# A change to a kernel

A Trainium2 kernel in raw Bass. Each change is traced through the code before it is run; then its result is given, and at the end why.

## The inputs

From the reference program:

~~~python
kernel_name = 'mk_prb_d1_jaxref_r8_3b51a7'
_drawn_inputs = setup_inputs
def setup_inputs(seed: int=0):
    np.random.seed(seed)
    _w = jnp.asarray
    def _L0_attn_setup():
        import jax, jax.numpy as jnp
        import numpy as np
        B, S, D, H = (2, 256, 256, 16)
        HD = D // H
        key = jax.random.key(seed)
        ks = jax.random.split(key, 5)
        scale = 0.02
        return {'hidden_states': jax.random.normal(ks[0], (B, S, D), dtype=jnp.float32), 'Wqkv_w': jax.random.normal(ks[1], (3 * D, D), dtype=jnp.float32) * scale, 'Wqkv_b': jax.random.normal(ks[2], (3 * D,), dtype=jnp.float32) * scale, 'out_w': jax.random.normal(ks[3], (D, D), dtype=jnp.float32) * scale, 'out_b': jax.random.normal(ks[4], (D,), dtype=jnp.float32) * scale}
    _L0_attn_in = _L0_attn_setup()
    def _L0_ffn_setup():
        import jax, jax.numpy as jnp
        import numpy as np
        CAP_FACTOR = 1.25
        MIN_CAPACITY = 4
        def _capacity(num_tokens, num_experts):
            cap = int(np.floor(CAP_FACTOR * num_tokens / num_experts))
            cap += cap % 2
            return max(cap, MIN_CAPACITY)
        key = jax.random.key(seed)
        k1, k2, k3, k4 = jax.random.split(key, 4)
        B, S, H, I, E = (4, 256, 256, 1024, 8)
        inputs = jax.random.normal(k1, (B, S, H), dtype=jnp.float32)
        gate_weight = jax.random.normal(k2, (E, H), dtype=jnp.float32) * np.sqrt(0.1 / H)
        wi = jax.random.normal(k3, (E, H, I), dtype=jnp.float32) * np.sqrt(0.1 / H)
        wo = jax.random.normal(k4, (E, I, H), dtype=jnp.float32) * np.sqrt(0.1 / I)
        return {'inputs': inputs, 'gate_weight': gate_weight, 'wi': wi, 'wo': wo}
    _L0_ffn_in = _L0_ffn_setup()
    _d = {'L0_attn_hidden_states': _L0_attn_in['hidden_states'], 'L0_attn_Wqkv_w': _L0_attn_in['Wqkv_w'], 'L0_attn_Wqkv_b': _L0_attn_in['Wqkv_b'], 'L0_attn_out_w': _L0_attn_in['out_w'], 'L0_attn_out_b': _L0_attn_in['out_b'], 'L0_ffn_gate_weight': _L0_ffn_in['gate_weight'], 'L0_ffn_wi': _L0_ffn_in['wi'], 'L0_ffn_wo': _L0_ffn_in['wo']}
    _x0 = _d['L0_attn_hidden_states']
    _d['L0_attn_hidden_states'] = jax.random.normal(jax.random.fold_in(jax.random.key(seed), 1), (4, 512, 256), dtype=_x0.dtype)
    del _x0
    return _d
def setup_inputs(seed=0):
    import zlib
    import numpy as np
    out = dict(_drawn_inputs(seed))
    spreads = {}
    factors = {'L0_attn_Wqkv_w': 8.0,
     'L0_attn_Wqkv_b': 7.451,
     'L0_attn_out_w': 5.837,
     'L0_attn_out_b': 12.34,
     'L0_ffn_gate_weight': 5.624,
     'L0_ffn_wi': 5.288,
     'L0_ffn_wo': 5.146}
    for name, (base, spread) in spreads.items():
        noise = np.random.default_rng([zlib.crc32(name.encode()), seed]).standard_normal(out[name].shape)
        drawn = base * np.exp(spread * noise) if base else spread * noise
        out[name] = jnp.asarray(drawn.astype(out[name].dtype))
    for name, factor in factors.items():
        out[name] = (out[name] * factor).astype(out[name].dtype)
    return out
~~~

## The kernel

This version passes the check below. Parts that the changes do not touch are left out, as marked.

~~~python
from contextlib import ExitStack
import concourse.bass as bass
from concourse import mybir
F32 = mybir.dt.float32
F32R = mybir.dt.float32r
BF16 = mybir.dt.bfloat16
I32 = mybir.dt.int32
ALU = mybir.AluOpType
ACT = mybir.ActivationFunctionType
AX_X = mybir.AxisListType.X
P = 128
HIGH, LOW = 0, 1
# ... lines 13 to 18 left out
def transformer_block(nc, x_in, wqkv_in, bqkv_in, wo_in, bo_in, gate_in, wi_in, wout_in, out):
    B, S, D = x_in.shape
    T = B * S
    NT = T // P
    TB = S // P
    KT = D // P
    H = 16
    HD = D // H
# ... lines 27 to 29 left out
    FT = FF // P
    HALF = FT // 2
# ... lines 32 to 34 left out
    NTERM = len(Q_TERMS)
    MAX_ROW = NTERM * HD
    ROWS = MAX_ROW + 2
    HALF_ROWS = P // 2
    HG = 4
    HP = HG // 2
    BP = H // 2
    GROUPS = B * H // HG
    PAIRS = GROUPS // 2
    GPB = H // HG
    ROW_TILES = [(r, min(P, CAP - r)) for r in range(0, CAP, P)]
    VG = D + E
    QK_TILES = 2 * KT
    RING = 8
    ROUTE_TILES = (NT // 2, NT)
# ... lines 50 to 59 stand in the diff
    WEIGHTS_BEHIND = (9, 10, 12, 13)
    GATHER_AT = (1, 5, 9, 12)
    COMBINE_AT = (3, 7, 11, 13)
    assert S == 4 * P and D == 2 * P and FT == 8 and len(ROW_TILES) == 3 and GPB == 4 and HG * HD * 2 == P
    ctx = ExitStack()
    with ctx:
        def sem(name):
            return ctx.enter_context(nc.semaphore(name))
        base = (nc.sbuf_base + 31) // 32 * 32
        ARENA = 206 * 1024
        ctx.enter_context(nc.sbuf_tensor("arena", [P, ARENA // 4], F32))
        cursor = [0]
        def place(name, shape, dtype, at=None):
            size = 2 if dtype == BF16 else 4
# ... lines 74 to 84 left out
        acc = new("acc", [P, NT, D], F32)
        xn = new("xn", [P, NT, D], F32)
# ... lines 87 to 91 left out
        xT_h, at = place("xT_h", [P, B, KT, S], F32R, r_stack)
        xT_l, at = place("xT_l", [P, B, KT, S], F32R, at)
# ... lines 94 to 107 left out
        w_rows = new("w_rows", [P, 3 * KT, D], F32)
        woT = place("woT", [P, KT, D], F32, r_weights + 2 * KT * (2 * D + VG) * 4)[0]
# ... lines 110 to 130 left out
        gate_rows = place("gate_rows", [E, D], F32, cursor[0])[0]
        xdT_h = new("xdT_h", [P, KT, CAP], F32R)
        xdT_l = new("xdT_l", [P, KT, CAP], F32R)
        wo_rows = new("wo_rows", [P, KT, D], F32)
# ... lines 135 to 142 left out
        ident = new("ident", [P, P], F32)
        ones_r = new("ones_r", [2, S], F32)
        earlier = new("earlier", [P, P], BF16)
# ... lines 146 to 156 left out
        mv = new("mv", [P, B, TB, 2], F32)
        vare = new("vare", [P, B, TB], F32)
        rstd = new("rstd", [P, B, TB], F32)
# ... lines 160 to 164 left out
        c_c = new("c_c", [P, NT], F32)
        c_d = new("c_d", [P, NT], F32)
        keep = new("keep", [P, NT], F32)
        weight = new("weight", [P, NT], F32)
        dump_i = new("dump_i", [P, NT], I32)
        t_a = new("t_a", [P, NT, E], F32)
        t_b = new("t_b", [P, NT, E], F32)
        warm = new("warm", [P, 1], F32)
        dump = new("dump", [P, NT], F32)
        to_slot = new("to_slot", [P, NT], I32)
        from_slot = new("from_slot", [P, NT], I32)
        y_tok = xn
        ps = ctx.enter_context(nc.psum_tensor("ps", [P, 8, 512], F32))
        parts_d = nc.dram_tensor("parts_scratch", [B, 2, 2, D, S], F32).ap()
# ... lines 179 to 184 stand in the diff
        s_wT, s_wTh, s_wTl = sem("s_wT"), sem("s_wTh"), sem("s_wTl")
        s_xT, s_xTh, s_xTl = sem("s_xT"), sem("s_xTh"), sem("s_xTl")
        s_v, s_vg = sem("s_v"), sem("s_vg")
        s_mask, s_count, s_countb = sem("s_mask"), sem("s_count"), sem("s_countb")
        s_route, s_exp8, s_oneh, s_rank = sem("s_route"), sem("s_exp8"), sem("s_oneh"), sem("s_rank")
        s_index = sem("s_index")
        d_scatter, s_pad = sem("d_scatter"), sem("s_pad")
        s_bvb, s_bvp, s_bias, s_xb = sem("s_bvb"), sem("s_bvp"), sem("s_bias"), sem("s_xb")
        s_qk, s_hi, s_lo = sem("s_qk"), sem("s_hi"), sem("s_lo")
        d_parts = [sem(f"d_parts{n}") for n in range(RING)]
        d_raw = [sem(f"d_raw{k}") for k in range(4)]
        w_hi = [sem(f"w_hi{k}") for k in range(4)]
        w_lo = [sem(f"w_lo{k}") for k in range(4)]
        s_yhalf = sem("s_yhalf")
        s_xdT0, s_xdh0, s_xdl0 = sem("s_xdT0"), sem("s_xdh0"), sem("s_xdl0")
        d_xd, s_xdT, s_xdh, s_xdl = [sem(f"d_xd{n}") for n in range(4)], sem("s_xdT"), sem("s_xdh"), sem("s_xdl")
        s_h, s_gelu, s_gh, s_gl = sem("s_h"), sem("s_gelu"), sem("s_gh"), sem("s_gl")
        s_y, s_yT, s_yb, s_yr, d_y = sem("s_y"), sem("s_yT"), sem("s_yb"), sem("s_yr"), sem("d_y")
        d_gather = [sem(f"d_gather{b}") for b in range(B)]
        s_wy, s_comb = sem("s_wy"), sem("s_comb")
        d_stack = [sem(f"d_stack{n}") for n in range(4)]
        d_ones = [sem("d_ones0"), sem("d_ones1")]
        s_vz, s_vslot = sem("s_vz"), sem("s_vslot")
        s_smax, s_red, s_mhi, s_msplit = sem("s_smax"), sem("s_red"), sem("s_mhi"), sem("s_msplit")
        s_mT, s_mev = sem("s_mT"), sem("s_mev")
        d_mrow = [sem("d_mrow0"), sem("d_mrow1")]
        s_st, s_exp, s_pv = sem("s_st"), sem("s_exp"), sem("s_pv")
        s_pt, s_rs, s_ctx = sem("s_pt"), sem("s_rs"), sem("s_ctx")
        s_cT, s_cTh, s_cTl, s_prj = sem("s_cT"), sem("s_cTh"), sem("s_cTl"), sem("s_prj")
        s_last_pt, s_last_rs = sem("s_last_pt"), sem("s_last_rs")
        s_last_ctx, s_last_cT = sem("s_last_ctx"), sem("s_last_cT")
        s_last_op, s_last_acc = sem("s_last_op"), sem("s_last_acc")
        s_woh, s_wol = sem("s_woh"), sem("s_wol")
        s_op, s_acc, d_out = sem("s_op"), sem("s_acc"), sem("d_out")
# ... lines 219 to 223 left out
        x_tiles = x_in.rearrange("b (t p) d -> b p t d", p=P)
# ... lines 225 to 227 left out
        N_QK = B * QK_TILES
# ... lines 229 to 258 left out
        def wait_used(eng, k, e):
            if k < 2:
                eng.wait_ge(s_h, HALF * e + 2 * (k + 1))
            else:
                eng.wait_ge(s_yhalf if k == 2 else s_y, e + 1)
        def rows_sem(e):
            return d_xd[e if e < 2 else 2 + e % 2]
        def load_rows(eng, e):
            rows = xd[e % 2]
            if e == 2:
                eng.wait_ge(s_xdT0, KT)
            elif after(e, 2):
                eng.wait_ge(s_xdT, e - 2)
            eng.dma_start(rows[:, 0:2, :], xd_d[bass.ds(e * CAP, 2 * P), :].rearrange("(t p) d -> p t d", p=P)
# ... lines 273 to 284 stand in the diff
            def load_piece(k, e):
                if after(e, 0):
                    sp.wait_ge(w_lo[k], e)
                if k < 2:
                    src = wi_flat[:, bass.ds(e * KT, KT), (k % 2) * HALF * P:(k % 2 + 1) * HALF * P]
                else:
                    src = wout_flat[:, bass.ds(e * FT + (k % 2) * HALF, HALF), :]
                sp.dma_start(piece(k, raw_wi, raw_wo), src).then_inc(d_raw[k], 16)
            def store_rows(e):
                sp.wait_ge(s_yr, 2 * e + 2)
                sp.dma_start(yd_d[bass.ds(e * CAP, 2 * P), :].rearrange("(t p) d -> p t d", p=P), y_rows[:, 0:2, :]
                             ).then_inc(d_y, 16)
                sp.dma_start(yd_d[bass.ds(e * CAP + 2 * P, CAP - 2 * P), :], y_rows[0:CAP - 2 * P, 2, :]).then_inc(d_y, 16)
            sp.wait_ge(d_zero, 16)
            for k in range(4):
                load_piece(k, 0)
            for n in range(N_QK):
                b, m = divmod(n, QK_TILES)
                sp.wait_ge(s_lo, n + 1)
                if n == RING:
                    sp.wait_ge(d_scatter, 16 * NT)
                    load_rows(sp, 0)
                    sp.wait_ge(rows_sem(0), 32)
                dst = parts_d[b, m // KT].rearrange("c (m p) s -> p c m s", p=P)[:, :, m % KT, :]
                sp.dma_start(dst, parts[:, n % RING, :, :].bitcast(F32)).then_inc(d_parts[n % RING], 16)
                if n in WEIGHTS_BEHIND:
                    load_piece(WEIGHTS_BEHIND.index(n), 1)
            def expert(e):
                if before(e, E - 2):
                    load_rows(sp, e + 2)
# ... lines 315 to 324 left out
            def load_max(g):
                sp.wait_ge(s_mev, g + 1)
                for pr in range(HP):
                    for half in range(2):
                        row = half * HALF_ROWS + MAX_ROW
                        dst = stack[row:row + 2, g // GPB % 2, 0, first_pair(g) + 2 * pr, :].rearrange("r (i t) -> r i t", t=P)
                        at = 2 * TB * (HP * half + pr)
                        sp.dma_start(dst.bitcast(F32), mrow[at:at + 2 * TB, g % 2, :].bitcast(F32)).then_inc(d_mrow[g % 2], 16)
            load_max(0)
            store_rows(E - 1)
            for g in range(1, GROUPS):
                load_max(g)
                if g % GPB == 3 and g > GPB:
                    b = g // GPB - 1
                    sp.wait_ge(s_acc, 4 * b + 4)
                    sp.dma_start(out_tiles[b], acc[:, b * TB:(b + 1) * TB, :]).then_inc(d_out, 16)
            for half in range(2):
                t = slice(2 * half, 2 * half + 2)
                sp.wait_ge(s_last_acc, 1 + half)
                sp.dma_start(out_tiles[B - 1][:, t, :], acc[:, (B - 1) * TB:, :][:, t, :]).then_inc(d_out, 16)
            sp.wait_ge(d_out, 16 * (B + 1))
        @block.gpsimd
        def _(pool):
            pool.memset(ident[:], 0.0).then_inc(s_pool, 1)
# ... lines 349 to 351 left out
            pool.affine_select(out=ident[:], in_=ident[:], compare_op=ALU.not_equal, fill=1.0, base=0,
# ... lines 353 to 359 left out
                pool.memset(descend[:, e:e + 1], float(E - e)).then_inc(s_const, 1)
                pool.memset(starts[:, e:e + 1], float(e * CAP)).then_inc(s_const, 1)
            pool.iota(m_i[:], [[1, NT * E]], base=0, channel_multiplier=-1).then_inc(s_const, 1)
            pool.iota(dump_i[:], [[P, NT]], base=SLOTS, channel_multiplier=1).then_inc(s_const, 1)
            pool.wait_ge(s_const, 3 + 2 * E + 2)
            pool.wait_ge(s_pool, 4)
            pool.memset(xd_even[CAP - 2 * P:P, 2, :], 0.0).then_inc(s_pad, 1)
            pool.wait_ge(s_pad, 1)
            pool.wait_ge(d_x[B - 1], 16)
            per = SLOTS // P
            pool.dma_start(xd_d[0:SLOTS, :].rearrange("(p r) d -> p r d", r=per),
                           zeros[:, :].unsqueeze(1).to_broadcast([P, per, D])).then_inc(d_zero, 16)
            def split_low(k, e):
# ... lines 373 to 378 stand in the diff
                    pool.wait_ge(s_index, 1)
                elif t == ROUTE_TILES[0]:
                    pool.wait_ge(s_index, 2)
                pool.indirect_dma_start(out=xd_d, out_offset=bass.IndirectOffsetOnAxis(ap=to_slot[:, t:t + 1], axis=0),
                                        in_=xn[:, t, :], in_offset=None).then_inc(d_scatter, 16)
            def split_output_weights():
                pool.wait_ge(s_bvp, 1)
                pool.tensor_copy(woT_h[:], woT[:]).then_inc(s_woh, 1)
                pool.wait_ge(s_woh, 1)
                pool.tensor_tensor(woT_l[:], woT[:], woT_h[:].bitcast(F32), ALU.subtract).then_inc(s_wol, 1)
                pool.wait_ge(s_wol, 1)
            pool.wait_ge(d_scatter, 16 * NT)
            pool.wait_ge(s_qk, N_QK)
# ... lines 392 to 396 left out
            def load_stack(p, sides=(0, 1)):
                b = p // 2
                for which in sides:
                    for r, part in enumerate((Q_TERMS, K_TERMS)[which]):
                        src = parts_d[b, which, part][p % 2 * P:(p % 2 + 1) * P, :].rearrange(
                            "(h m c) s -> h c m s", h=2, c=HD)
                        for half in range(2):
                            lo = half * HALF_ROWS
                            dst = stack[lo + r:lo + MAX_ROW:NTERM, b % 2, which, p % 2 * HG:(p % 2 + 1) * HG, :]
                            pool.dma_start(dst.bitcast(F32), src[half]).then_inc(d_stack[p % 4], 16)
# ... lines 407 to 416 left out
            def add_bias(b):
# ... lines 418 to 420 left out
                pool.tensor_tensor(acc[:, tiles, :], acc[:, tiles, :], bias[:, :].unsqueeze(1).to_broadcast([P, TB, D]),
                                   ALU.add).then_inc(s_xb, 1)
            def split_max(g):
# ... lines 424 to 430 left out
                pool.tensor_tensor(mpart[:, u, :, 1, :], maxima, mpart[:, u, :, 0, :].bitcast(F32), ALU.subtract
                                   ).then_inc(s_msplit, 1)
            def copy_v(g):
# ... lines 434 to 437 left out
                src = vg[:, b * TB:(b + 1) * TB, c // 2 * P:(c // 2 + 1) * P].rearrange("p t (j u c) -> p u t j c", u=2, c=HD)
                pool.tensor_copy(vslot[:, u, :, :, u * HD:(u + 1) * HD], src[:, u]).then_inc(s_vslot, 1)
            def normalise(g):
# ... lines 441 to 445 left out
                pool.tensor_tensor(ctx_sb[:, :, cols], turned[:, :, cols], rsum[:, u].unsqueeze(2).to_broadcast([P, S // 32, HD]),
                                   ALU.mult).then_inc(s_ctx, 1)
            def context_low(q):
                pool.wait_ge(s_cTh, q + 1)
                pool.tensor_tensor(ctxT_l[:], ctxT[:], ctxT_h[:].bitcast(F32), ALU.subtract).then_inc(s_cTl, 1)
# ... lines 451 to 477 left out
            def combine(b):
                tiles = slice(b * TB, (b + 1) * TB)
                pool.wait_ge(d_gather[b], 16 * TB)
                pool.tensor_tensor(y_tok[:, tiles, :], y_tok[:, tiles, :],
                                   weight[:, tiles].unsqueeze(2).to_broadcast([P, TB, D]), ALU.mult).then_inc(s_wy, 1)
                pool.wait_ge(s_wy, b + 1)
                pool.tensor_tensor(acc[:, tiles, :], acc[:, tiles, :], y_tok[:, tiles, :], ALU.add).then_inc(s_comb, 1)
            def accumulate(q, half):
# ... lines 486 to 490 left out
                tiles = acc[:, q // 2 * TB + 2 * half:q // 2 * TB + 2 * half + 2, :]
# ... lines 492 to 499 left out
            for g in range(GROUPS):
# ... lines 501 to 514 left out
                            pool.wait_ge(d_parts[n], 32)
                    load_stack(p + 2)
                if u == 1:
                    normalise(g - 1)
                if g in COMBINE_AT:
                    combine(COMBINE_AT.index(g))
                    add_bias(COMBINE_AT.index(g))
                if u == 1 and p >= 1:
                    accumulate(p - 1, 0)
                if u == 0 and p >= 2:
                    accumulate(p - 2, 1)
                if g + 2 < GROUPS:
                    split_max(g + 2)
                if 1 <= g < GROUPS - 1:
# ... lines 529 to 537 stand in the diff
                for kt in range(KT):
                    yield wT_h[:, kt, 512:512 + VG], ps[:, 4 + kt, 0:VG]
                for kt in range(KT):
                    yield wT_h[:, kt, 0:512], ps[:, 2 + kt, :]
                yield b_cols[:], ps[:, 7, 0:3 * KT]
            def root(b):
                act.wait_ge(s_var, b + 1)
                act.activation(vare[:, b, :], vare[:, b, :], ACT.Sqrt).then_inc(s_root, 1)
            act.wait_ge(s_warm, 1)
            def tokens_high(b):
# ... lines 548 to 560 stand in the diff
                act.activation(bvb[:, kt, :], zeros[:, 0:P], ACT.Identity, bias=b_cols[:, QK_TILES + kt:QK_TILES + kt + 1]
                               ).then_inc(s_bvb, 1)
            def split_high(k, e):
                act.wait_ge(d_raw[k], 16 * e + 16)
                if after(e, 0):
                    wait_used(act, k, e - 1)
                act.activation(piece(k, wi_h, wo_h), piece(k, raw_wi, raw_wo), ACT.Copy).then_inc(w_hi[k], 1)
            def values_out(t):
                act.wait_ge(s_v, t + 1)
                act.activation(vg[:, t, :], ps[:, 6 + t % 2, 0:VG], ACT.Copy).then_inc(s_vg, 1)
            def parts_high(n):
                act.wait_ge(s_qk, n + 1)
                if n >= RING:
# ... lines 574 to 597 stand in the diff
            act.wait_ge(s_wTh, 6)
            def first_rows_high():
                for kt in range(KT):
                    act.wait_ge(s_xdT0, kt + 1)
                    act.activation(xdT_h[:, kt, :], ps[:, row_bank(0) + kt, 0:CAP], ACT.Copy).then_inc(s_xdh0, 1)
            def rows_high(e):
                act.wait_ge(s_xdT, e)
                if after(e, 0):
                    wait_used(act, 1, e - 1)
                act.activation(xdT_h[:], ps[:, row_bank(e):row_bank(e) + 2, 0:CAP], ACT.Copy).then_inc(s_xdh, 1)
            for n in range(QK_FIRST, N_QK):
                parts_high(n)
                if n in RAW_AT:
                    split_high(RAW_AT.index(n), 0)
            first_rows_high()
            def turn_max(g):
                act.wait_ge(s_mT, g + 1)
                act.activation(mrow[:, g % 2, :], ps[0:32, max_bank(g), 0:P], ACT.Copy).then_inc(s_mev, 1)
# ... lines 616 to 628 left out
            def expert(e):
# ... lines 630 to 645 left out
                act.activation(yT[:], ps[:, 2:4, 0:CAP], ACT.Copy).then_inc(s_yT, 1)
            for e in range(E):
                expert(e)
            def take_context(q):
# ... lines 650 to 652 left out
                act.activation(ctxT_h[:], ctxT[:], ACT.Copy).then_inc(s_cTh, 1)
            def take_projected(q, half):
# ... lines 655 to 657 left out
                act.activation(prj[:, half, :], ps[:, 7, :], ACT.Copy).then_inc(s_prj, 1)
# ... lines 659 to 670 left out
                for k in range(8):
                    exponential(g, k)
                    if k == 2 and g + 1 < GROUPS:
                        turn_max(g + 1)
                    if k == 6 and u == 0 and p >= 1 and g < MAXED:
                        take_context(p - 1)
                if u == 1 and p >= 1 and g < MAXED:
                    take_projected(p - 1, 0)
                if u == 0 and p >= 2 and g < MAXED:
                    take_projected(p - 2, 1)
        @block.vector
        def _(dve):
            ln, route = [0], [0]
            def chain(counter, semaphore, instruction):
# ... lines 685 to 702 stand in the diff
                last.then_inc(s_xn, 1)
            def weight_banks():
                for kt in range(KT):
                    yield wT_l[:, kt, 512:512 + VG], ps[:, 4 + kt, 0:VG], wT_h[:, kt, 512:512 + VG]
                for kt in range(KT):
                    yield wT_l[:, kt, 0:512], ps[:, 2 + kt, :], wT_h[:, kt, 0:512]
            dve.wait_ge(s_const, 3 + 2 * E + 2)
            dve.tensor_scalar(m_low[:], m_i[:], E - 1, None, ALU.bitwise_and).then_inc(s_mask, 1)
            dve.tensor_scalar(m_later[:], m_i[:], 0.0, None, ALU.is_gt).then_inc(s_mask, 1)
            dve.wait_ge(s_mask, 2)
            dve.tensor_scalar(m_same[:], m_low[:], 0.0, None, ALU.is_equal).then_inc(s_mask, 1)
# ... lines 714 to 722 stand in the diff
                dve.wait_ge(s_wTh, n + 1)
                dve.tensor_tensor(dst, src, high.bitcast(F32), ALU.subtract).then_inc(s_wTl, 1)
            def tokens_low(b):
                dve.wait_ge(s_xTh, b + 1)
                dve.tensor_tensor(xT_l[:, b, :, :], ps[:, XT_BANKS[b]:XT_BANKS[b] + 2, :],
# ... lines 728 to 734 stand in the diff
            def per_expert(row, n):
                return row[:, :].unsqueeze(1).to_broadcast([P, n, E])
            def newly(r):
                return slice(ROUTE_TILES[r - 1] if r else 0, ROUTE_TILES[r])
            def choose_experts(r):
                new = newly(r)
                n = new.stop - new.start
                a, c, hot = t_a[:, new, :], t_c[:, new, :], onehb[:, new, :]
                dve.wait_ge(s_vg, new.stop)
                logits = vg[:, new, D:D + E]
                chain(route, s_route, dve.tensor_reduce(c_a[:, new], logits, AX_X, ALU.max))
                chain(route, s_route, dve.tensor_tensor(a, logits, per_tile(c_a, new), ALU.subtract))
                chain(route, s_route, dve.scalar_tensor_tensor(out=c, in0=a, scalar=0.0, in1=per_expert(descend, n),
                                                               op0=ALU.is_equal, op1=ALU.mult))
                chain(route, s_route, dve.tensor_reduce(c_b[:, new], c, AX_X, ALU.max))
                dve.tensor_tensor(hot, c, per_tile(c_b, new), ALU.is_equal).then_inc(s_oneh, 1)
            def tile_counts(r):
                rows = ROUTE_TILES[r] * E
                dve.wait_ge(s_count, r + 1)
                dve.tensor_copy(countsb[0:rows, :], ps[0:rows, ROUTE_BANK, 256:256 + P]).then_inc(s_countb, 1)
            def slots(r):
# ... lines 756 to 758 left out
                chain(route, s_route, dve.tensor_tensor(c, onehb[:, new, :], per_expert(starts, n), ALU.mult))
                chain(route, s_route, dve.tensor_reduce(a, c, AX_X, ALU.add))
                dve.wait_ge(s_rank, r + 1)
                ranks = ps[:, ROUTE_BANK, new.start * E:new.stop * E].rearrange("p (t e) -> p t e", e=E)
                chain(route, s_route, dve.tensor_tensor(c, ranks, onehb[:, new, :], ALU.mult))
                chain(route, s_route, dve.tensor_reduce(b, c, AX_X, ALU.add))
                chain(route, s_route, dve.tensor_tensor(a, a, b, ALU.add))
                chain(route, s_route, dve.tensor_tensor(d, a, dump[:, new], ALU.subtract))
                chain(route, s_route, dve.scalar_tensor_tensor(out=d, in0=b, scalar=float(CAP), in1=d,
                                                               op0=ALU.is_lt, op1=ALU.mult))
                dve.tensor_tensor(to_slot[:, new], d, dump[:, new], ALU.add).then_inc(s_index, 1)
            def split_low(k, e):
                dve.wait_ge(w_hi[k], e + 1)
                dve.tensor_tensor(piece(k, wi_l, wo_l), piece(k, raw_wi, raw_wo), piece(k, wi_h, wo_h).bitcast(F32),
                                  ALU.subtract).then_inc(w_lo[k], 1)
            def first_rows_low():
                for kt in range(KT):
                    dve.wait_ge(s_xdh0, kt + 1)
                    dve.tensor_tensor(xdT_l[:, kt, :], ps[:, row_bank(0) + kt, 0:CAP], xdT_h[:, kt, :].bitcast(F32), ALU.subtract
                                      ).then_inc(s_xdl0, 1)
            def rows_low(e):
                dve.wait_ge(s_xdh, e)
                dve.tensor_tensor(xdT_l[:], ps[:, row_bank(e):row_bank(e) + 2, 0:CAP], xdT_h[:].bitcast(F32), ALU.subtract
                                  ).then_inc(s_xdl, 1)
            def parts_low(n):
                dve.wait_ge(s_hi, n + 1)
                dve.scalar_tensor_tensor(out=parts[:, n % RING, LOW, :], in0=ps[:, QK_BANKS[n % 3], :],
# ... lines 786 to 805 stand in the diff
            for n in range(QK_FIRST, N_QK):
                parts_low(n)
                if n in LOW_AT:
                    split_low(LOW_AT.index(n), 0)
            first_rows_low()
            dve.wait_ge(s_bvp, 1)
            dve.wait_ge(d_small, 16 * LOADS_SMALL)
            dve.tensor_tensor(bias[:], ps[:, 7, 0:D], bias[:], ALU.add).then_inc(s_bias, 1)
            def reduce_max(g, c):
                dve.wait_ge(s_smax, 8 * g + c + 1)
                if c == 0 and g > 1:
                    dve.wait_ge(s_msplit, g - 1)
                slot = 2 * (place_of_max(g, c) % 3) if g > 1 else FIRST_BANKS[c % 2]
                dve.tensor_reduce(negm[:, g % 2, c:HG * TB:8], ps[:, slot:slot + 2, :], AX_X, ALU.max,
                                  negate=True).then_inc(s_red, 1)
            def weights_of_tokens():
                chain(route, s_route, dve.tensor_scalar(keep[:], c_b[:], float(CAP), None, ALU.is_lt))
                dve.tensor_tensor(from_slot[:], c_c[:], keep[:], ALU.mult).then_inc(s_index, 1)
                dve.wait_ge(s_exp8, 1)
                chain(route, s_route, dve.tensor_reduce(c_a[:], t_b[:], AX_X, ALU.add))
                chain(route, s_route, dve.reciprocal(weight[:], c_a[:]))
                dve.tensor_tensor(weight[:], weight[:], keep[:], ALU.mult).then_inc(s_index, 1)
# ... lines 828 to 834 left out
            def expert(e):
                for j in range(HALF):
# ... lines 837 to 840 left out
                    dve.tensor_tensor(hidden[:, tiles, LOW, :], g32[:, j % 2, :, :], hidden[:, tiles, HIGH, :].bitcast(F32),
                                      ALU.subtract).then_inc(s_gl, 1)
# ... lines 843 to 853 left out
            def turn_out(g):
# ... lines 855 to 861 left out
                dve.reciprocal(rsum[:, u], sums).then_inc(s_rs, 1)
# ... lines 863 to 896 left out
            for half, (col, blocks) in enumerate(halves):
                dve.transpose(turned[:, blocks].rearrange("p b c -> p (b c)"), ps[:, 6, col]).then_inc(s_last_pt, 1)
                dve.wait_ge(s_last_pt, half + 1)
                dve.reciprocal(rsum[:, 1, blocks], turned[:, blocks, 0]).then_inc(s_last_rs, 1)
                dve.wait_ge(s_last_rs, half + 1)
                dve.tensor_tensor(ctx_sb[:, blocks, HD:], turned[:, blocks, HD:],
                                  rsum[:, 1, blocks].unsqueeze(2).to_broadcast([P, S // 64, HD]), ALU.mult).then_inc(s_last_ctx, 1)
                dve.wait_ge(s_last_ctx, half + 1)
                dve.transpose(ctxT[:, col], ctx_sb[:, blocks].rearrange("p b c -> p (b c)")).then_inc(s_last_cT, 1)
            for half in range(2):
                dve.wait_ge(s_last_op, half + 1)
                dve.wait_ge(s_acc, 2 * PAIRS - 3)
                tiles = acc[:, (B - 1) * TB + 2 * half:(B - 1) * TB + 2 * half + 2, :]
                bank = LAST_PROJECTED[half]
                dve.tensor_tensor(tiles, ps[:, bank:bank + 2, 0:D], tiles, ALU.add).then_inc(s_last_acc, 1)
        @block.tensor
        def _(pe):
            pe.wait_ge(s_const, 3)
            def keep_warm(products, bank):
                for _ in range(products):
                    pe.matmul(ps[:, bank, 0:P], onesb[:], onesb[:], start=True, stop=True)
            keep_warm(92, 0)
            def turn(dst, src, identity):
                return pe.transpose(dst, src, identity)
            def product(dst, w_parts, x_parts, first, last):
                (wh, wl), (xh, xl) = w_parts, x_parts
                pe.matmul(dst, wh, xh, start=first, stop=False)
                pe.matmul(dst, wl, xh, start=False, stop=False)
# ... lines 925 to 943 stand in the diff
                    last = turn(ps[:, 2 + kt, m * P:(m + 1) * P], w_rows[:, m, k], ident[:])
# ... lines 945 to 954 stand in the diff
                rows = ROUTE_TILES[r] * E
                pe.wait_ge(s_oneh, r + 1)
                pe.matmul(ps[0:rows, ROUTE_BANK, 256:256 + P], hot[:, 0:rows], onesb[:], start=True, stop=True
                          ).then_inc(s_count, 1)
            def rank(r):
                rows = ROUTE_TILES[r] * E
                pe.wait_ge(s_countb, r + 1)
                pe.wait_ge(s_mask, 5)
                new = slice(ROUTE_TILES[r - 1] * E if r else 0, rows)
                pe.matmul(ps[:, ROUTE_BANK, new], earlier[:], hot[:, new], start=True, stop=False)
                pe.matmul(ps[:, ROUTE_BANK, new], countsb[0:rows, :], tiles_before[0:rows, new],
                          start=False, stop=True).then_inc(s_rank, 1)
            def values(b, tiles):
                pe.wait_ge(s_xTl, b + 1)
                for i in tiles:
                    t = b * TB + i
                    if t >= 2:
                        pe.wait_ge(s_vg, t - 1)
                    for kt in range(KT):
                        col = slice(i * P, (i + 1) * P)
                        last = product(ps[:, 6 + t % 2, 0:VG], (xT_h[:, b, kt, col], xT_l[:, b, kt, col]),
                                       (wT_h[:, kt, 2 * D:], wT_l[:, kt, 2 * D:]), kt == 0, kt == KT - 1)
                    last.then_inc(s_v, 1)
            def queries_keys(n, steps=range(KT)):
# ... lines 979 to 986 stand in the diff
                    col = slice(m * P, (m + 1) * P)
                    last = product(ps[:, QK_BANKS[n % 3], :], (wT_h[:, kt, col], wT_l[:, kt, col]),
                                   (xT_h[:, b, kt, :], xT_l[:, b, kt, :]), kt == 0, kt == KT - 1)
                if KT - 1 in steps:
                    last.then_inc(s_qk, 1)
# ... lines 992 to 1011 stand in the diff
                pe.wait_ge(s_wTh, 6)
                pe.wait_ge(s_bvb, KT)
                for kt in range(KT):
                    last = pe.matmul(ps[:, 7, 0:D], bvb[:, kt, :], woT[:, kt, :], start=kt == 0, stop=kt == KT - 1)
                last.then_inc(s_bvp, 1)
            def turn_first_rows():
                pe.wait_ge(s_pad, 1)
                pe.wait_ge(rows_sem(0), 32)
                for kt in range(KT):
                    for r, (at, _) in enumerate(ROW_TILES):
                        last = turn(ps[:, row_bank(0) + kt, at:at + P], xd[0][:, r, kt * P:(kt + 1) * P], ident[:])
                    last.then_inc(s_xdT0, 1)
            def turn_rows(e):
# ... lines 1025 to 1030 left out
                for kt in range(KT):
                    for r, (at, _) in enumerate(ROW_TILES):
                        last = turn(ps[:, row_bank(e) + kt, at:at + P], xd[e % 2][:, r, kt * P:(kt + 1) * P], ident[:])
                last.then_inc(s_xdT, 1)
            for n in range(QK_FIRST, N_QK):
                if n == QK_FIRST + 1:
                    queries_keys(n, range(1))
                    count(1)
                    queries_keys(n, range(1, KT))
                    rank(1)
                else:
                    queries_keys(n)
                if n == QK_FIRST + 2:
# ... lines 1044 to 1047 left out
            def turn_max(g):
                pe.wait_ge(s_msplit, g + 1)
                turn(ps[0:2 * HG * TB, max_bank(g), 0:P], mpart[:, g % 2].rearrange("p j r t -> p (j r t)").bitcast(F32), ident[:]
# ... lines 1051 to 1070 left out
            def turn_back(e):
# ... lines 1072 to 1076 left out
                for r, (at, rows) in enumerate(ROW_TILES):
                    for kt in range(KT):
                        to = r % 2 * D + kt * P
                        last = turn(ps[0:rows, back_bank(e) + r // 2, to:to + P], yT[:, kt, at:at + rows], ident[:])
# ... lines 1081 to 1241 left out
            def project_last(half):
                pe.wait_ge(s_last_cT, half + 1)
                for i in range(2):
                    col = slice((2 * half + i) * P, (2 * half + i + 1) * P)
                    last = pe.matmul(ps[:, LAST_PROJECTED[half] + i, 0:D], ctxT[:, col], woT[:, (PAIRS - 1) % 2, :],
# ... lines 1247 to 1271 left out
~~~

## The check

Each version is built for the chip and then run in the instruction-level simulator with its race detector on. The run must end, and the outputs must be finite and agree with the reference within bounds. A version can fail by a data race, a semaphore race, a deadlock, NaN or inf, wrong values, a read of memory that it has not written, or a refusal by the build. The simulator fills memory that was never written with NaN and refuses most reads of bytes that still belong to an earlier tile.

## Change 1, to the kernel above

~~~diff
--- before.py
+++ after.py
@@ -50,10 +50,11 @@
     ROUTE_BANK = 3
     ROW_BANKS = (0, 4)
     QK_BANKS = (4, 5, 2)
-    QK_FIRST = 3
+    QK_FIRST = 4
+    POOL_NORMALISES = 2
     RAW_AT = (5, 7, 9, 11)
     LOW_AT = (12, 14)
-    XT_BANKS = (0, 4, 0, 0)
+    XT_BANKS = (0, 0, 0, 0)
     HIDDEN_BANKS = (0, 6)
     SPARE_BANK = 4
     STACK = BP * S
@@ -179,6 +180,7 @@
         xd_d = nc.dram_tensor("slots_scratch", [SLOTS + T, D], F32).ap()
         yd_d = nc.dram_tensor("expert_rows_scratch", [SLOTS, D], F32).ap()
         d_x = [sem(f"d_x{b}") for b in range(B)]
+        d_x_first, d_w_values, s_rstd = sem("d_x_first"), sem("d_w_values"), sem("s_rstd")
         d_w, d_small, d_zero = sem("d_w"), sem("d_small"), sem("d_zero")
         s_const, s_pool, s_warm = sem("s_const"), sem("s_pool"), sem("s_warm")
         s_ln, s_var, s_root, s_xn = sem("s_ln"), sem("s_var"), sem("s_root"), sem("s_xn")
@@ -273,12 +275,14 @@
                           ).then_inc(rows_sem(e), 16)
             eng.dma_start(rows[0:CAP - 2 * P, 2, :], xd_d[bass.ds(e * CAP + 2 * P, CAP - 2 * P), :]
                           ).then_inc(rows_sem(e), 16)
-        LOADS_W, LOADS_SMALL = 4, 1
+        LOADS_W, LOADS_SMALL = 3, 1
         STACK_LOADS = 4 * NTERM
         block = ctx.enter_context(nc.Block())
         @block.sync
         def _(sp):
-            for b in range(B):
+            sp.dma_start(acc[:, 0:TB // 2, :], x_tiles[0][:, 0:TB // 2, :]).then_inc(d_x_first, 16)
+            sp.dma_start(acc[:, TB // 2:TB, :], x_tiles[0][:, TB // 2:TB, :]).then_inc(d_x[0], 16)
+            for b in range(1, B):
                 if b == 2:
                     sp.wait_ge(d_w, 16 * LOADS_W)
                 sp.dma_start(acc[:, b * TB:(b + 1) * TB, :], x_tiles[b]).then_inc(d_x[b], 16)
@@ -373,6 +377,13 @@
                 pool.wait_ge(w_hi[k], e + 1)
                 pool.tensor_tensor(piece(k, wi_l, wo_l), piece(k, raw_wi, raw_wo), piece(k, wi_h, wo_h).bitcast(F32),
                                    ALU.subtract).then_inc(w_lo[k], 1)
+            for b in range(POOL_NORMALISES, B):
+                pool.wait_ge(s_rstd, b + 1)
+                for t in range(b * TB, (b + 1) * TB):
+                    last = pool.tensor_scalar(xn[:, t, :], acc[:, t, :], mv[:, b, t % TB, 0:1], rstd[:, b, t % TB:t % TB + 1],
+                                              ALU.subtract, ALU.mult)
+                last.then_inc(s_xn, 1)
+            pool.wait_ge(s_xn, B)
             pool.wait_ge(d_zero, 16)
             for t in range(NT):
                 if t == 0:
@@ -529,9 +540,11 @@
                     copy_v(g + 1)
         @block.scalar
         def _(act):
-            act.dma_start(w_rows[:], wqkv_in.rearrange("(m p) d -> p m d", p=P)).then_inc(d_w, 16)
+            w_tiles = wqkv_in.rearrange("(m p) d -> p m d", p=P)
+            act.dma_start(w_rows[:, QK_TILES:, :], w_tiles[:, QK_TILES:, :]).then_inc(d_w_values, 16)
+            act.dma_start(gate_rows[:], gate_in).then_inc(d_w_values, 16)
+            act.dma_start(w_rows[:, 0:QK_TILES, :], w_tiles[:, 0:QK_TILES, :]).then_inc(d_w, 16)
             act.dma_start(wo_rows[:], wo_in.rearrange("(m p) d -> p m d", p=P)).then_inc(d_w, 16)
-            act.dma_start(gate_rows[:], gate_in).then_inc(d_w, 16)
             act.dma_start(b_rows[:], bqkv_in.rearrange("(m p) -> m p", p=P)).then_inc(d_w, 16)
             act.dma_start(bias[:], bo_in.rearrange("(a d) -> a d", a=1).to_broadcast([P, D])).then_inc(d_small, 16)
             def weight_banks():
@@ -548,13 +561,19 @@
                 act.wait_ge(s_xT, b + 1)
                 act.activation(xT_h[:, b, :, :], ps[:, XT_BANKS[b]:XT_BANKS[b] + 2, :], ACT.Copy).then_inc(s_xTh, 1)
             act.activation(warm[:], warm[:], ACT.Sqrt)
-            root(0)
-            for n, (dst, src) in enumerate(weight_banks()):
+            banks = list(weight_banks())
+            def weights_high(n):
+                dst, src = banks[n]
                 act.wait_ge(s_wT, n + 1)
                 act.activation(dst, src, ACT.Copy).then_inc(s_wTh, 1)
-                if n == KT - 1:
-                    tokens_high(0)
-                    root(1)
+            root(0)
+            weights_high(0)
+            weights_high(1)
+            tokens_high(0)
+            root(1)
+            weights_high(2)
+            weights_high(3)
+            weights_high(4)
             act.wait_ge(s_wTh, 2 * KT + 1)
             act.wait_ge(s_pool, 4)
             for kt in range(KT):
@@ -574,24 +593,25 @@
                     act.wait_ge(d_parts[n % RING], 16 * (n // RING))
                 act.activation(parts[:, n % RING, HIGH, :], ps[:, QK_BANKS[n % 3], :], ACT.Identity,
                                bias=b_cols[:, n % QK_TILES:n % QK_TILES + 1]).then_inc(s_hi, 1)
-            values_out(0)
-            values_out(1)
+            for t in range(TB):
+                values_out(t)
             tokens_high(1)
             root(2)
-            for t in range(2, 2 * TB):
+            parts_high(0)
+            parts_high(1)
+            root(3)
+            for t in range(TB, 2 * TB):
                 values_out(t)
             tokens_high(2)
-            root(3)
-            parts_high(0)
-            parts_high(1)
+            parts_high(2)
             act.wait_ge(s_wT, 6)
-            act.activation(woT[:], ps[:, 2, :].rearrange("p (k d) -> p k d", k=KT), ACT.Copy).then_inc(s_wTh, 1)
+            act.activation(woT[:], ps[:, 3, :].rearrange("p (k d) -> p k d", k=KT), ACT.Copy).then_inc(s_wTh, 1)
             values_out(2 * TB)
             values_out(2 * TB + 1)
             tokens_high(3)
             values_out(2 * TB + 2)
             values_out(2 * TB + 3)
-            parts_high(2)
+            parts_high(3)
             for t in range(3 * TB, NT):
                 values_out(t)
             act.activation(warm[:], warm[:], ACT.Gelu)
@@ -685,18 +705,24 @@
                 instruction.then_inc(semaphore, 1)
                 counter[0] += 1
                 dve.wait_ge(semaphore, counter[0])
-            def statistics(b):
-                dve.wait_ge(d_x[b], 16)
+            def partial_statistics(b):
                 for t in range(TB):
+                    if b == 0 and t == 0:
+                        dve.wait_ge(d_x_first, 16)
+                    if t == (TB // 2 if b == 0 else 0):
+                        dve.wait_ge(d_x[b], 16)
                     last = dve.bn_stats(stats[:, t, :], acc[:, b * TB + t, :])
                 chain(ln, s_ln, last)
+            def variance(b):
                 for t in range(TB):
                     last = dve.bn_aggr(mv[:, b, t, :], stats[:, t, :])
                 chain(ln, s_ln, last)
                 dve.tensor_scalar(vare[:, b, :], mv[:, b, :, 1], EPS, None, ALU.add).then_inc(s_var, 1)
+            def inverse_deviation(b):
+                dve.wait_ge(s_root, b + 1)
+                dve.reciprocal(rstd[:, b, :], vare[:, b, :]).then_inc(s_rstd, 1)
             def normalise_tokens(b):
-                dve.wait_ge(s_root, b + 1)
-                chain(ln, s_ln, dve.reciprocal(rstd[:, b, :], vare[:, b, :]))
+                dve.wait_ge(s_rstd, b + 1)
                 for t in range(TB):
                     last = dve.tensor_scalar(xn[:, b * TB + t, :], acc[:, b * TB + t, :], mv[:, b, t, 0:1],
                                              rstd[:, b, t:t + 1], ALU.subtract, ALU.mult)
@@ -714,9 +740,10 @@
             dve.tensor_copy(dump[:], dump_i[:]).then_inc(s_mask, 1)
             dve.wait_ge(s_mask, 4)
             dve.tensor_tensor(tiles_before[:], m_same[:], m_later[:], ALU.mult).then_inc(s_mask, 1)
-            statistics(0)
+            partial_statistics(0)
+            variance(0)
+            inverse_deviation(0)
             normalise_tokens(0)
-            statistics(1)
             banks = list(weight_banks())
             def weights_low(n):
                 dst, src, high = banks[n]
@@ -728,7 +755,10 @@
                                   xT_h[:, b, :, :].bitcast(F32), ALU.subtract).then_inc(s_xTl, 1)
             weights_low(0)
             weights_low(1)
+            partial_statistics(1)
             tokens_low(0)
+            variance(1)
+            inverse_deviation(1)
             normalise_tokens(1)
             def per_tile(column, tiles):
                 return column[:, tiles].unsqueeze(2).to_broadcast([P, tiles.stop - tiles.start, E])
@@ -786,20 +816,24 @@
                                          scalar=b_cols[:, n % QK_TILES:n % QK_TILES + 1],
                                          in1=parts[:, n % RING, HIGH, :].bitcast(F32), op0=ALU.add, op1=ALU.subtract
                                          ).then_inc(s_lo, 1)
-            statistics(2)
-            tokens_low(1)
-            normalise_tokens(2)
             weights_low(2)
             weights_low(3)
-            statistics(3)
+            partial_statistics(2)
+            tokens_low(1)
+            variance(2)
+            inverse_deviation(2)
+            partial_statistics(3)
+            variance(3)
+            inverse_deviation(3)
             choose_experts(0)
+            parts_low(0)
+            tile_counts(0)
+            parts_low(1)
             tokens_low(2)
-            tile_counts(0)
-            normalise_tokens(3)
             slots(0)
+            parts_low(2)
             tokens_low(3)
-            for n in range(QK_FIRST):
-                parts_low(n)
+            parts_low(3)
             choose_experts(1)
             tile_counts(1)
             slots(1)
@@ -925,19 +959,20 @@
                 return pe.matmul(dst, wh, xl, start=False, stop=last)
             def turn_tokens(b):
                 pe.wait_ge(s_xn, b + 1)
-                if b >= 2:
-                    pe.wait_ge(s_xTl, 2 * b - 3)
+                if b >= 1:
+                    pe.wait_ge(s_xTl, b)
                 for kt in range(KT):
                     for t in range(TB):
                         last = turn(ps[:, XT_BANKS[b] + kt, t * P:(t + 1) * P], xn[:, b * TB + t, kt * P:(kt + 1) * P], ident[:])
                 last.then_inc(s_xT, 1)
-            pe.wait_ge(d_w, 16 * LOADS_W)
+            pe.wait_ge(d_w_values, 32)
             for kt in range(KT):
                 k = slice(kt * P, (kt + 1) * P)
                 for m in range(2):
                     turn(ps[:, 4 + kt, m * P:(m + 1) * P], w_rows[:, 4 + m, k], ident[:])
                 turn(ps[:, 4 + kt, 2 * P:2 * P + E], gate_rows[:, k], ident[0:E, 0:E]).then_inc(s_wT, 1)
             turn_tokens(0)
+            pe.wait_ge(d_w, 16 * LOADS_W)
             for kt in range(KT):
                 k = slice(kt * P, (kt + 1) * P)
                 for m in range(4):
@@ -945,10 +980,10 @@
                 last.then_inc(s_wT, 1)
             turn(ps[:, 7, 0:3 * KT], b_rows[:], ident[0:3 * KT, 0:3 * KT]).then_inc(s_wT, 1)
             def turn_output_weights():
-                pe.wait_ge(s_wTl, 3)
+                pe.wait_ge(s_wTl, 4)
                 for kt in range(KT):
                     for m in range(KT):
-                        last = turn(ps[:, 2, kt * D + m * P:kt * D + (m + 1) * P], wo_rows[:, m, kt * P:(kt + 1) * P], ident[:])
+                        last = turn(ps[:, 3, kt * D + m * P:kt * D + (m + 1) * P], wo_rows[:, m, kt * P:(kt + 1) * P], ident[:])
                 last.then_inc(s_wT, 1)
             hot = onehb[:].rearrange("p t e -> p (t e)")
             def count(r):
@@ -979,8 +1014,6 @@
                 b, m = divmod(n, QK_TILES)
                 if n == 0:
                     pe.wait_ge(s_wTl, 4)
-                if n == 2:
-                    pe.wait_ge(s_wTh, 6)
                 if n > 2:
                     pe.wait_ge(s_lo, n - 2)
                 for kt in steps:
@@ -992,20 +1025,20 @@
             keep_warm(24, 6)
             pe.wait_ge(s_wTl, 2)
             pe.wait_ge(s_wTh, 5)
-            values(0, range(2))
+            values(0, range(TB))
             turn_tokens(1)
-            values(0, range(2, TB))
+            queries_keys(0)
+            queries_keys(1)
             values(1, range(TB))
             turn_tokens(2)
-            queries_keys(0)
-            queries_keys(1)
+            queries_keys(2)
+            turn_output_weights()
             count(0)
-            turn_output_weights()
             values(2, range(2))
             rank(0)
             turn_tokens(3)
             values(2, range(2, TB))
-            queries_keys(2)
+            queries_keys(3)
             values(3, range(TB))
             def project_bias():
                 pe.wait_ge(s_vg, NT)
~~~

### Trace

1. The diff, in order.
 - `QK_FIRST` 3→4; `POOL_NORMALISES = 2`; `XT_BANKS` becomes banks 0-1 for every batch.
 - New semaphores `d_x_first`, `d_w_values`, `s_rstd`; `LOADS_W` 4→3.
 - SP loads batch 0 of `acc` in two halves.
 - Pool writes `xn` for b=2,3, increments `s_xn`, then waits `s_xn >= 4`.
 - ACT queue: `w_rows` is loaded in two parts, `gate_rows` counts on `d_w_values`.
 - ACT body: copies reordered; `woT` is read from bank 3 instead of bank 2.
 - DVE: statistics split into three functions; `parts_low`, `tokens_low`, `choose_experts` reordered.
 - PE: `turn_tokens` waits `s_xTl >= b`; the first wait on a load is `d_w_values`; output weights go to bank 3 with wait `s_wTl >= 4`; `if n == 2: wait s_wTh 6` is removed; schedule reordered.

2. Load counts. `d_w` now gets `w_rows[:, 0:QK_TILES]`, `wo_rows` and `b_rows`: 3 × 16 = 48 = `16 * LOADS_W`. `d_w_values` gets two DMAs, 32, and PE waits for 32, the full sum. PE's first transposes read `w_rows[:, 4 + m]` and `gate_rows`, exactly those two loads. SP's `b == 2` wait uses 48 too. Closed.

3. Batch 0 of `acc`. TB=4. At t=0 DVE waits `d_x_first`, at t=2 `d_x[0]`. Tiles 0,1 are the first half and 2,3 the second. For b≥1 the `d_x[b]` wait comes at t=0. Closed.

4. Does `stats` get overwritten too early? `partial_statistics(1)` follows `variance(0)`, whose `bn_aggr` is chained on `s_ln`. `partial_statistics(3)` follows `variance(2)`, also chained. Closed.

5. Pool normalisation. Operands are SBUF with two [P,1] F32 pointers, so Pool touches no PSUM. `s_rstd >= 3` comes from DVE's `inverse_deviation(2)`, later in DVE's order than the `mv` chain and than `normalise_tokens(1)`'s `s_xn` increment. The Trainium skill's TensorE page calls the VectorE queue strict FIFO. DVE therefore takes `s_xn` to 2 before Pool takes it to 3 and 4, so the two writers of the count do not mix. The scatters read `xn` after `pool.wait_ge(s_xn, B)`. Each Q7 core works on its own partitions, and these ops read nothing from a previous Pool output across cores. Closed.

6. Token banks 0-1. `turn_tokens(1)` waits `s_xTl >= 1`, which follows ACT's `tokens_high(0)` and DVE's `tokens_low(0)`. Likewise b=2 waits 2 and b=3 waits 3. No overwrite.

7. Deadlock question. PE: values(0), turn_tokens(1), qk0, qk1, values(1), turn_tokens(2), qk2, output weights, count(0), values(2, 0:2), rank(0), turn_tokens(3).
 - `root(3)` on ACT stands behind `parts_high(1)`, needing `s_qk >= 2`. qk0 needs `s_wTl >= 4`, which DVE gives before `partial_statistics(2)`.
 - `inverse_deviation(3)` then passes, and Pool gives `s_xn` 4.
 - `choose_experts(0)` needs `s_vg >= 8`, from ACT's `values_out(7)`, which needs values(1) and so `s_xTl >= 2`; `tokens_low(1)` precedes it on DVE.
 - `tile_counts(0)` needs count(0), whose only wait is `s_oneh >= 1`.
 - values(2, 0:2) needs `s_xTl >= 3`; `tokens_low(2)` stands before `slots(0)`, which needs rank(0). No cycle.
 - values(2, 2:4) needs `s_vg` 9 and 10, reached after ACT's `woT` copy, which needs `s_wT` 6, already issued by PE. qk3 needs `s_lo >= 1`. No cycle.

8. Banks of the query/key tiles. Banks are 4, 5, 2, then 4 for n=3. Banks 4 and 5 held the value weights, free after `s_wTl >= 2`; bank 2 held a query/key weight tile, free after `s_wTl >= 4`, waited at n=0. The old reason for the n=2 wait was `woT` in bank 2; bank 2 no longer holds it. That removal is sound for bank 2, but bank 3 needs its own check.

9. Bank 3. `turn_output_weights` waits `s_wTl >= 4`, so the weight tile of bank 3 has been read. It then fills `ps[:, 3, 0:512]`: kt=0 in columns 0-255, kt=1 in columns 256-511. ACT reads it all by `act.activation(woT[:], ps[:, 3, :]...)`, which raises `s_wTh` to 6. Now `ROUTE_BANK = 3`. The next PE instruction is `count(0)`: `pe.matmul(ps[0:rows, ROUTE_BANK, 256:256 + P], hot[:, 0:rows], onesb[:], start=True, ...)`, with rows = 8·8 = 64. It writes partitions 0-63, columns 256-383 of bank 3, inside the second half of the transposed output weights.

10. Does anything make `count(0)` wait for ACT's read? Its wait is `pe.wait_ge(s_oneh, 1)`. DVE raises that in `choose_experts(0)` after `s_vg >= 8`. ACT raises `s_vg` to 8 in `values_out(7)`, and only afterwards runs `tokens_high(2)`, `parts_high(2)`, `wait_ge(s_wT, 6)` and the `woT` copy. So `s_oneh` does not cover the copy. Earlier PE waits are `s_vg` up to 6 in values(1), `s_xn >= 3` and `s_xTl >= 2` in turn_tokens(2), and `s_wTl >= 4`; none follows the copy. The first printed PE wait on `s_wTh >= 6` is in the bias projection, much later. The write and the read are unordered.

11. `rank(0)` adds to it: it writes columns 0-63 of bank 3 after `s_countb >= 1`, `s_mask >= 5` and values(2, 0:2), whose last wait is `s_vg >= 8`. That is again before the copy in ACT's order. DVE's `tile_counts(0)` also reads bank 3 beside ACT's read, with no order between them. The Trainium skill's PSUM page says two engines in one bank and quadrant at once collide, reads against reads included.

12. Weighing. Loads, statistics, the Pool share and the waits form no cycle and no unwritten read. The fault is in bank 3: `count(0)` may overwrite the output weights before or while ACT copies them, because the removed `s_wTh` wait has no counterpart ahead of the routing matmul. The missing order holds on every schedule, and a race detector should report it before any comparison of values; corrupted `woT` would be the consequence if the write lands first. The forecast is a data race on PSUM bank 3 between PE and ACT.

Verdict before the run: it fails with a data race (chance of passing: 4 in 100).

### Result

The version failed with a data race.

~~~text
PsumBankConflict: PSUM bank conflict (core 0): Activation READ(ps) and the earlier PE WRITE(ps) both use PSUM bank 3, partitions 0-31, and nothing orders them: the earlier instruction is PE instruction #226 and engine Activation is only synchronized with PE instructions through #225.
Prior Instruction I-2774 :  PE Matmult wait:S[s_oneh]>=1 out=[dt.float32@ps_set+1792:[[4096, 64], [1, 128]]] in=[dt.bfloat16@onesb_96_set:[[128, 128], [1, 128]], dt.bfloat16@onehb_112_set:[[128, 128], [1, 64]]] start_tensor_calc=True stop_tensor_calc=True tile_size=(128, 64) tile_position=(0, 0)  update:S[s_count]++1
Current Instruction I-996 : ACT Activation wait:S[s_wT]>=6 out=[dt.float32@woT_67_set:[[512, 128], [1, 512]]] in=[dt.float32@ps_set+1536:[[4096, 128], [1, 512]], 0, 1, 0] func=ActivationFunctionType.Copy  update:S[s_wTh]++1
~~~

## Trying a fix

Steps 9 and 10 found this: I-2774 is `count(0)`, writing at ps_set+1792, and I-996 is the `woT` copy reading 512 columns from ps_set+1536. PE must wait for `s_wTh >= 6` before `count(0)`; that also covers `rank(0)` and, through `s_count`, `tile_counts(0)`.

~~~diff
--- before.py
+++ after.py
@@ -1034,4 +1034,5 @@
             queries_keys(2)
             turn_output_weights()
+            pe.wait_ge(s_wTh, 6)
             count(0)
             values(2, range(2))
~~~

The copy's sixth increment now precedes every routing write to bank 3. The new wait should not deadlock: ACT reaches the copy after tokens_high(2), parts_high(2) and s_wT 6, all fed by PE work before count(0), while root(3) needs DVE work before choose_experts(0). DVE stops only at tile_counts(0), after what ACT needs. The remaining risk is a second fault hidden behind the first, perhaps in the left-out aliased SBUF placements. Chance of passing: 87 in 100.

The patched version passed the check.

The pass confirms that `pe.wait_ge(s_wTh, 6)` orders `count(0)` behind the `woT` copy without a deadlock, and shows no second fault; the patched version was not run on a chip. The patch cures the fault. It gives up the overlap of `count(0)` with ACT's work up to and including the copy, and keeps the whole change. The same wait could stand inside `count(r)`, ahead of its matmul.

## Why change 1 failed

The deciding rule is in the Trainium skill's PSUM page: engines that share a bank and quadrant need an order between them. By that page a chip would be harmed as well, with `PSUM_COLLISION` or wrong reads when they overlap; by the code, `woT` is corrupted if the matmul lands first (not run).

Before the change, separate banks protected the pair. The deleted n == 2 wait guarded bank 2 and ran after `count(0)` and `rank(0)`.

The trace in hindsight. The trace's forecast was right, by the right cause. Steps 9 and 10 decided it, and both hold. Step 12 gives the removed `s_wTh` wait as the reason, and that part is wrong: in the old order of the PE queue that wait stood behind `count(0)` and `rank(0)`, so it never ordered them. Put back under `if n == 2:` in the changed order, it would stand ahead of `turn_output_weights()`, whose transposes the `woT` copy needs, and PE would wait forever.

The further accesses of step 11 are not in the message. In the patched version both follow `count(0)` and so the new wait. Its pass also shows that the loads, the Pool share and the bank 0-1 reuse, all kept, satisfy the check. It ran to its end with the orders of step 7 and one wait more; the failing version's own freedom from deadlock was not shown by a completed run.

To carry over. When a change moves a temporary to another PSUM bank, list every other access to the new bank that shares a quadrant with it, reads included. For each, check that queue order between PE instructions (different row tiles apart) or a chain of waits puts it before the temporary's first write or after its last read.
